# A change to a kernel

A Trainium2 kernel in raw Bass. Each change is traced through the code before it is run; then its result is given, and at the end why.

## The inputs

From the reference program:

~~~python
kernel_name = 'mk_gps_d4_gnn_r16_392c74'
~~~

The reference program's inputs, by name, type and shape:

~~~text
x: float32 [625, 512]
src: int32 [20625]
dst: int32 [20625]
edge_attr_32: float32 [20625, 32]
edge_attr_64: float32 [20625, 64]
edge_type_6: int32 [20625]
node_vec1: float32 [625, 1]
L0_gnn_Wq: float32 [512, 512]
L0_gnn_Wk: float32 [512, 512]
L0_gnn_Wv: float32 [512, 512]
L0_gnn_Wo: float32 [512, 512]
L0_gnn_ln1_g: float32 [512]
L0_gnn_ln1_b: float32 [512]
L0_gnn_ln2_g: float32 [512]
L0_gnn_ln2_b: float32 [512]
L0_gnn_W1: float32 [512, 128]
L0_gnn_b1: float32 [128]
L0_gnn_W2: float32 [128, 512]
L0_gnn_b2: float32 [512]
L0_mix_Wq: float32 [512, 512]
L0_mix_bq: float32 [512]
L0_mix_Wk: float32 [512, 512]
L0_mix_bk: float32 [512]
L0_mix_Wv: float32 [512, 512]
L0_mix_bv: float32 [512]
L0_mix_Wp: float32 [512, 512]
L0_mix_bp: float32 [512]
L0_mix_gamma_q: float32 [1]
L0_mix_beta_q: float32 [1]
L0_mix_gamma_k: float32 [1]
L0_mix_beta_k: float32 [1]
L0_mix_qG1: float32 [64, 64]
L0_mix_qG2: float32 [64, 64]
L0_mix_kG1: float32 [64, 64]
L0_mix_kG2: float32 [64, 64]
L0_ffn_Wg: float32 [512, 8]
L0_ffn_bg: float32 [8]
L0_ffn_W1: float32 [8, 512, 512]
L0_ffn_b1: float32 [8, 512]
L0_ffn_W2: float32 [8, 512, 512]
L0_ffn_b2: float32 [8, 512]
L1_gnn_f_w1: float32 [64, 16]
L1_gnn_f_b1: float32 [16]
L1_gnn_f_w2: float32 [16, 16]
L1_gnn_f_b2: float32 [16]
L1_gnn_s1_w: float32 [4, 16, 512]
L1_gnn_s1_b: float32 [4, 512]
L1_gnn_b1_w: float32 [4, 16, 512]
L1_gnn_b1_b: float32 [4, 512]
L1_gnn_wq: float32 [4, 512, 512]
L1_gnn_bq: float32 [4, 512]
L1_gnn_wk: float32 [4, 512, 512]
L1_gnn_bk: float32 [4, 512]
L1_gnn_wv: float32 [4, 512, 512]
L1_gnn_bv: float32 [4, 512]
L1_gnn_wo: float32 [4, 512, 512]
L1_gnn_bo: float32 [4, 512]
L1_gnn_s2_w: float32 [4, 16, 512]
L1_gnn_s2_b: float32 [4, 512]
L1_gnn_b2_w: float32 [4, 16, 512]
L1_gnn_b2_b: float32 [4, 512]
L1_gnn_m_w1: float32 [4, 512, 512]
L1_gnn_m_b1: float32 [4, 512]
L1_gnn_m_w2: float32 [4, 512, 512]
L1_gnn_m_b2: float32 [4, 512]
L1_mix_qkv_w: float32 [1536, 512]
L1_mix_qkv_b: float32 [1536]
L1_mix_out_w: float32 [512, 512]
L1_mix_out_b: float32 [512]
L1_mix_ln_gamma: float32 [512]
L1_mix_ln_beta: float32 [512]
L1_ffn_gate_w: float32 [8, 512]
L1_ffn_w1: float32 [8, 1024, 512]
L1_ffn_w2: float32 [8, 512, 1024]
L1_ffn_sg_gate: float32 [1024, 512]
L1_ffn_sg_up: float32 [1024, 512]
L1_ffn_sg_down: float32 [512, 1024]
L2_gnn_W_edge: float32 [96, 512]
L2_gnn_b_edge: float32 [512]
L2_gnn_W1: float32 [512, 512]
L2_gnn_b1: float32 [512]
L2_gnn_W2: float32 [512, 512]
L2_gnn_b2: float32 [512]
L2_mix_w_qkv: float32 [1536, 512]
L2_mix_w_proj: float32 [512, 512]
L2_mix_b_proj: float32 [512]
L2_ffn_w_gate: float32 [1408, 512]
L2_ffn_w_up: float32 [1408, 512]
L2_ffn_w_down: float32 [512, 1408]
L3_gnn_W_lower: float32 [512, 128]
L3_gnn_b_lower: float32 [128]
L3_gnn_W1: float32 [6, 128, 128]
L3_gnn_b1: float32 [128]
L3_gnn_W2: float32 [6, 128, 128]
L3_gnn_b2: float32 [128]
L3_gnn_W3: float32 [6, 128, 128]
L3_gnn_b3: float32 [128]
L3_gnn_W_upper: float32 [128, 512]
L3_gnn_b_upper: float32 [512]
L3_gnn_W_skip: float32 [512, 512]
L3_gnn_b_skip: float32 [512]
L3_mix_W_qkv: float32 [1536, 512]
L3_mix_W_out: float32 [512, 512]
L3_mix_b_out: float32 [512]
L3_ffn_pos_w: float32 [512, 1, 3]
L3_ffn_pos_b: float32 [512]
L3_ffn_qkv_w: float32 [1536, 512]
L3_ffn_qkv_b: float32 [1536]
L3_ffn_wo_w: float32 [512, 512]
L3_ffn_wo_b: float32 [512]
~~~

## The kernel

This version passes the check below. Parts that the changes do not touch are left out, as marked.

~~~python
from contextlib import ExitStack, contextmanager
import numpy as np
import concourse.bass as bass
from concourse import mybir
ALU = mybir.AluOpType
ACT = mybir.ActivationFunctionType
AX = mybir.AxisListType
F32 = mybir.dt.float32
F16 = mybir.dt.float16
BF16 = mybir.dt.bfloat16
I32 = mybir.dt.int32
U32 = mybir.dt.uint32
N = 625
D = 512
R = 125
NT = N // R
KB = D // 128
NP = N + 1
HALF = NP // 2
E = 20625
NCH = E // R
CPI = 5
FPI = 15
EF = 97
NREL = 6
WD = 32
NW = -(-N // WD)
WC = NREL * WD
WS = NT * WC
GC = 3
NG = NCH // GC
GW = 5
FAR = 64
TB = 2560
VS = 520
UC = 2048
RING = 8
NEXP = 8
H1B = 8
SUMS = 35
FB = 11
NBLK = 4
MASKED = -1.0e30
LEAST = -3.0e38
LN_EPS = 1.0e-5
TAU = 2 * np.pi
TAU_A = 6.28125
TAU_B = float(np.float32(TAU - TAU_A).view(np.int32) // 4096 * 4096 and
              (np.float32(TAU - TAU_A).view(np.int32) // 4096 * 4096).astype(np.int32).view(np.float32))
TAU_C = float(TAU - TAU_A - TAU_B)
ROUND = 1.5 * 2 ** 23
RINGS = {f"unit_full{s}": 16 for s in range(RING)} | {f"unit_free{s}": 1 for s in range(RING)}
def each(name, per, count):
    return {f"{name}{i}": per for i in range(count)}
# ... lines 55 to 61 stand in the diff
    "expert1": {k: 2 * v for k, v in RINGS.items()} | each("filled", 16, 2) | each("drained", 16, 2)
               | each("bank_filled", 5, 4) | each("bank_drained", 5, 4),
    "block": RINGS | each("filled", 31, 2) | each("drained", 31, 2)
             | each("bank_filled", 9, 4) | each("bank_drained", 9, 4)
             | dict(arrived=24, dve_step=40, pool_step=2, var_ready=2, rstd_ready=2,
                    max_ready=20, exp_done=20),
}
class Counts:
    def __init__(self):
        self.k, self.loops, self.slot, self.bank, self.unit = {}, [], 0, 0, 0
    def at(self, sem, k):
        for reg, per in self.loops:
            if per.get(sem.name, 0):
                k = reg * per[sem.name] + k
        return k
    def now(self, sem):
        return self.at(sem, self.k.get(sem.name, 0))
    def next(self, sem, by=1):
        self.k[sem.name] = self.k.get(sem.name, 0) + by
        return self.now(sem)
@contextmanager
def repeat(eng, c, name, times):
    with eng.Fori(0, times) as i:
        began = dict(c.k)
        c.loops.append((i, LOOPS[name]))
        yield i
        for sem, k in list(c.k.items()):
            by = k - began.get(sem, 0)
            if by:
                assert LOOPS[name].get(sem) == by, (name, sem, by, LOOPS[name].get(sem))
                c.k[sem] = k + (times - 1) * by
        c.loops.pop()
def gps_network(nc, t, out, n_units, stop=None):
    rel_dram = nc.dram_tensor("relation_counts", (NW, R, WS), F32, kind="Internal").ap()
    with ExitStack() as ctx:
        def sb(name, cols, dt=F32):
            return ctx.enter_context(nc.sbuf_tensor(name, [128, cols], dt))
        def sem(name):
            return ctx.enter_context(nc.semaphore(name))
        ring = sb("ring", RING * UC)
        X, XN, G, XT = sb("X", TB), sb("XN", TB), sb("G", TB), sb("XT", TB)
        arena = sb("arena", 4 * TB + NT * VS)
        biases = sb("biases", 2 * NT * NP)
# ... lines 105 to 117 left out
        mx, nm = sb("mx", 4), sb("nm", 4)
        Z, rz = sb("Z", 16), sb("rz", 16)
        top, topi, topf = sb("top", 8 * NT), sb("topi", 8 * NT, U32), sb("topf", 8 * NT)
        wts, comb = sb("wts", 4 * NT), sb("comb", 8 * NT)
        kept = sb("kept", 600)
        emb, cond = sb("emb", NP), sb("cond", NP)
        def rows(buf, cols=D):
            return buf[:, 0:NT * cols].rearrange("p (r d) -> p r d", r=NT)
        def trans(buf, blocks=KB):
            return buf[:, 0:blocks * NP].rearrange("p (k n) -> p k n", k=blocks)
        Q0, K0, V0, A0, Y0 = (arena[:, a:b] for a, b in
                              ((0, TB), (TB, 2 * TB), (2 * TB, 2 * TB + NT * VS),
                               (2 * TB + NT * VS, 3 * TB + NT * VS), (3 * TB + NT * VS, 4 * TB + NT * VS)))
        Xr, XNr, Gr, XTt = rows(X), rows(XN), rows(G), trans(XT)
        QT, KT, YT, Ar = trans(Q0), trans(K0), trans(Y0), rows(A0)
        Kr, V = rows(K0), V0.rearrange("p (r d) -> p r d", r=NT)
        HT = arena[:, 0:FB * NP].rearrange("p (k n) -> p k n", k=FB)
        REL = arena[:, 0:NT * 768].rearrange("p (r d) -> p r d", r=NT)
        TOTW = arena[:, 0:NT * NW * WD].rearrange("p (r n) -> p r n", r=NT)
        TOT = TOTW[:, :, 0:NP]
        CNT = arena[:, NT * NW * WD:NT * NW * WD + NT * NP].rearrange("p (r n) -> p r n", r=NT)
        onehots = arena[:, 2 * NT * NW * WD:2 * NT * NW * WD + NT * NP]
        OH = onehots[:, 0:GC * NP // 2].bitcast(BF16).rearrange("p (b n) -> p b n", b=GC)
        OK = onehots[:, GC * NP // 2:GC * (NP + WC) // 2].bitcast(BF16).rearrange("p (b n) -> p b n", b=GC)
        OHF = onehots[:, 0:CPI * NP // 2].bitcast(BF16).rearrange("p (b n) -> p b n", b=CPI)
        at = 2 * NT * NW * WD + CPI * NP // 2
        parts = arena[:, at:at + (3 * CPI * 3 * EF + 1) // 2 + 1].bitcast(BF16)[:, 0:3 * CPI * 3 * EF]
        FP = parts.rearrange("p (b j a e) -> p b j a e", b=3, j=CPI, a=3)
# ... lines 146 to 151 stand in the diff
        stage = biases[:, 0:2 * WS].rearrange("p (b q t d) -> p b q t d", b=2, q=NT, t=NREL)
        B0 = biases[:, 0:NT * NP].rearrange("p (r n) -> p r n", r=NT)
        B1 = biases[:, NT * NP:2 * NT * NP].rearrange("p (r n) -> p r n", r=NT)
        loads = [arena[:, NT * 768:NT * 768 + GW * WS], biases[:, 0:GW * WS]]
        CR = [l.rearrange("p (w q t d) -> p w q t d", w=GW, q=NT, t=NREL) for l in loads]
        Pv = P[:, :].rearrange("p (b n) -> p b n", b=2)
        TMP = Pv
        P3 = biases[:, 0:3 * NP].rearrange("p (b n) -> p b n", b=3)
        left = G[:, 0:3 * NP].rearrange("p (b n) -> p b n", b=3)
        PTv = PT[:, :].rearrange("p (b j n) -> p b j n", b=2, j=NT)
        KVv = KV[:, :].rearrange("p (j d) -> p j d", j=4)
        PS = ctx.enter_context(nc.psum_tensor("PS", [128, 8, 512], F32))
        consts_landed = sem("consts_landed")
        unit_full = [sem(f"unit_full{s}") for s in range(RING)]
        unit_free = [sem(f"unit_free{s}") for s in range(RING)]
        filled = [sem(f"filled{s}") for s in range(2)]
        drained = [sem(f"drained{s}") for s in range(2)]
        bank_filled = [sem(f"bank_filled{s}") for s in range(4)]
        bank_drained = [sem(f"bank_drained{s}") for s in range(4)]
        arrived = sem("arrived")
        dve_step, act_step, pool_step = sem("dve_step"), sem("act_step"), sem("pool_step")
        var_ready, rstd_ready, rows_ready = sem("var_ready"), sem("rstd_ready"), sem("rows_ready")
        max_ready, exp_done, masked = sem("max_ready"), sem("exp_done"), sem("masked")
        spans_ready, spans_turned = sem("spans_ready"), sem("spans_turned")
        key_ready = sem("key_ready")
        onehot_ready = sem("onehot_ready")
        onehot_used = [sem(f"onehot_used{j}") for j in range(GC)]
        window_filled = [sem(f"window_filled{b}") for b in range(2)]
        window_read = [sem(f"window_read{b}") for b in range(2)]
# ... lines 181 to 187 stand in the diff
        elu_neg, elu_exp = sem("elu_neg"), sem("elu_exp")
        z_ready = sem("z_ready")
        abs_ready, scaled, quantised = sem("abs_ready"), sem("scaled"), sem("quantised")
        rel_landed = [sem("rel_landed0"), sem("rel_landed1")]
        passed = sem("passed")
        out_stored = sem("out_stored")
        CONSTS = 16 * 7
        def anchor(e):
            e.sem_inc(passed, 1)
        def meet(e, c):
            if c.loops:
                anchor(e)
            e.drain().then_inc(arrived, 1)
            e.wait_ge(arrived, c.next(arrived, 4))
            anchor(e)
        def slot_ap(s, p=128):
            return PS[0:p, 2 * s:2 * s + 2, 0:HALF]
        def scores_ap(s):
            return PS[0:R, 2 * s:2 * s + 2, :].rearrange("p b n -> p (b n)")[:, 0:N]
        def take_slot(pe, c):
            s = c.slot % 2
            c.slot += 1
            pe.wait_ge(drained[s], c.now(filled[s]))
            c.next(filled[s])
            c.next(drained[s])
            return s
        def take_bank(pe, c):
            b = c.bank % 4
            c.bank += 1
            pe.wait_ge(bank_drained[b], c.now(bank_filled[b]))
# ... lines 218 to 253 left out
        def release(e, s):
            e.sem_inc(unit_free[s], 1)
# ... lines 256 to 282 left out
        def pe_attend(pe, c, heads, dh, chosen):
# ... lines 284 to 293 left out
            def turn(i):
# ... lines 295 to 300 left out
                return b, c.now(filled[b])
# ... lines 302 to 322 left out
        def pe_attend_top(pe, c, heads, dh):
            for what, i in top_order(NT * heads):
# ... lines 325 to 341 left out
                pe.wait_ge(drained[b], c.now(filled[b]))
# ... lines 343 to 347 left out
        def pe_linear_attend(pe, c, krows):
# ... lines 349 to 354 left out
            for b in range(4):
                pe.wait_ge(bank_drained[b], c.now(bank_drained[b]))
# ... lines 357 to 362 left out
        def act_drain_T(act, c, dst, func, outs, bias=None, scale=None, freed=None, func_per=None):
            for o in range(outs):
                s = await_slot(act, c)
                if freed is not None and o == outs - 1:
                    release(act, freed)
                more = {}
                if bias is not None:
                    more["bias"] = bias(o)
                if scale is not None:
# ... lines 372 to 375 left out
        def act_drain_transposed(act, c, dst, bias=None):
            for r in range(NT):
                b = await_bank(act, c)
                src = PS[:, 4 + b, 0:KB * R].rearrange("p (k n) -> p k n", k=KB)
                if bias is None:
                    act.activation(dst[:, :, r * R:(r + 1) * R], src, ACT.Copy).then_inc(bank_drained[b], 1)
                else:
                    for k in range(KB):
                        ins = act.activation(dst[:, k, r * R:(r + 1) * R], src[:, k, :], ACT.Identity, bias=bias(k))
                    ins.then_inc(bank_drained[b], 1)
        def act_attend(act, c, heads, summed):
            total = NT * heads
            def exps(i):
# ... lines 389 to 391 left out
                more = dict(accum_out=Z[0:R, r % 2 * 8 + h:r % 2 * 8 + h + 1]) if summed else {}
# ... lines 393 to 398 left out
            for i in range(total):
                s = await_slot(act, c)
                act.activation(PTv[0:R, i % 2, 0:3, :], PS[0:R, 2 * s, 0:3 * R].rearrange("p (j n) -> p j n", j=3),
                               ACT.Copy)
                act.activation(PTv[0:R, i % 2, 3:5, :], PS[0:R, 2 * s + 1, 0:2 * R].rearrange("p (j n) -> p j n", j=2),
                               ACT.Copy).then_inc(drained[s], 1)
# ... lines 405 to 407 left out
        def act_attend_top(act, c, heads, scale):
# ... lines 409 to 414 left out
            for what, i in top_order(NT * heads):
# ... lines 416 to 423 left out
                act.activation(PTv[0:R, i % 2, 0:3, :], PS[0:R, 2 * s, 0:3 * R].rearrange("p (j n) -> p j n", j=3),
                               ACT.Copy)
                act.activation(PTv[0:R, i % 2, 3:5, :], PS[0:R, 2 * s + 1, 0:2 * R].rearrange("p (j n) -> p j n", j=2),
                               ACT.Copy).then_inc(drained[s], 1)
                if ahead:
                    exps()
        def act_linear_attend(act, c, scale):
            for j in range(4):
                b = await_bank(act, c)
                act.activation(KVv[0:64, j, 0:65], PS[0:64, 4 + b, 0:65], ACT.Copy, scale=scale)
                act.activation(KVv[64:128, j, 65:130], PS[64:128, 4 + b, 65:130], ACT.Copy,
                               scale=scale).then_inc(bank_drained[b], 1)
            pass_slots(c, NT)
        def dve_norm(v, c, src, dst, gain=None, shift=None, cond=False, signal=None, stats=True):
# ... lines 438 to 440 left out
            v.wait_ge(dve_step, c.now(dve_step))
            anchor(v)
            for r in range(NT):
                ins = v.bn_aggr(mv[0:R, 2 * r:2 * r + 2], st[0:R, 6 * r:6 * r + 6])
            ins.then_inc(var_ready, 1)
            c.next(var_ready)
            v.wait_ge(rstd_ready, c.next(rstd_ready))
            for r in range(NT):
                ins = v.tensor_scalar(dst[0:R, r, :], src[0:R, r, :], mv[0:R, 2 * r:2 * r + 1], rs[0:R, r:r + 1],
                                      ALU.subtract, ALU.mult)
                if gain is None and not cond:
                    ins.then_inc(rows_ready, 1)
                    k = c.next(rows_ready)
                else:
                    ins.then_inc(dve_step, 1)
                    k = c.next(dve_step)
            if gain is not None:
# ... lines 458 to 475 left out
        def pool_rstd(g, c):
            g.wait_ge(var_ready, c.next(var_ready))
            anchor(g)
            g.tensor_scalar(rs[0:R, :], mv[0:R, :].rearrange("p (r a) -> p r a", a=2)[:, :, 1], LN_EPS, None,
                            ALU.add).then_inc(pool_step, 1)
            g.wait_ge(pool_step, c.next(pool_step))
# ... lines 482 to 486 left out
        def dve_drain_rows(v, c, dst, row=None, freed=()):
            for r in range(NT):
# ... lines 489 to 493 left out
                if row is None:
                    ins = v.tensor_copy(dst(r), p)
                else:
                    ins = v.tensor_tensor(dst(r), p, row(r), ALU.add)
                ins.then_inc(bank_drained[b], 1)
        def tile_of(buf):
            return lambda r: buf[0:R, r, :]
        def await_own_banks(e, c):
            for b in range(4):
                e.wait_ge(bank_drained[b], c.now(bank_drained[b]))
        def await_own_slots(e, c):
            for s in range(2):
                e.wait_ge(drained[s], c.now(drained[s]))
        def dve_values(v, c, freed, bias=None):
            for r in range(NT):
# ... lines 509 to 513 left out
                if bias is None:
                    ins = v.tensor_copy(dst, src)
                else:
                    ins = v.tensor_tensor(dst, src, bias.rearrange("p (h d) -> p h d", d=64), ALU.add)
                ins.then_inc(bank_drained[b], 1)
        def dve_accumulate(v, c, dst, freed, row=None, stats=False):
# ... lines 520 to 523 left out
            for r in range(NT + 1):
# ... lines 525 to 531 left out
                if r > 0:
                    v.wait_ge(*written)
                    anchor(v)
                    v.bn_stats(st[0:R, 6 * (r - 1):6 * r], dst[0:R, r - 1, :]).then_inc(dve_step, 1)
                    c.next(dve_step)
                if r < NT:
                    written = bank_drained[b], c.now(bank_drained[b])
        def dve_attend(v, c, heads, dh, bias, scale):
            total = NT * heads
            def score(i):
                r, h = divmod(i, heads)
                s = await_slot(v, c)
                anchor(v)
# ... lines 545 to 547 left out
                v.wait_ge(drained[s], c.now(drained[s]))
# ... lines 549 to 573 left out
        def dve_linear_attend(v, c, guard):
            pass_banks(c, 4)
            for r in range(NT):
# ... lines 577 to 579 left out
                if guard is not None:
# ... lines 581 to 585 left out
                    v.wait_ge(dve_step, c.now(dve_step))
                    v.reciprocal(rz[0:R, z0:z0 + 8], rz[0:R, z0:z0 + 8]).then_inc(dve_step, 1)
                    v.wait_ge(dve_step, c.next(dve_step))
                for b in range(2):
                    dst = Ar[0:R, r, b * 256:(b + 1) * 256].rearrange("p (h d) -> p h d", d=64)
                    if guard is None:
                        ins = v.tensor_copy(dst, pairs[b][:, :, 0:64])
                    else:
                        ins = v.tensor_tensor(dst, pairs[b][:, :, 0:64],
                                              rz[0:R, z0 + 4 * b:z0 + 4 * b + 4].unsqueeze(2).to_broadcast([R, 4, 64]),
                                              ALU.mult)
                ins.then_inc(drained[s], 1)
# ... lines 598 to 606 left out
        def dve_gate(v, c, row=None):
# ... lines 608 to 611 left out
            if row is None:
# ... lines 613 to 616 left out
            v.wait_ge(bank_drained[b], c.now(bank_drained[b]))
# ... lines 618 to 620 left out
            v.wait_ge(dve_step, c.now(dve_step))
            for r in range(NT):
                ins = v.max_index(topi[0:R, 8 * r:8 * r + 8], top[0:R, 8 * r:8 * r + 8], logits[:, 8 * r:8 * r + 8])
            topv = top[0:R, :].rearrange("p (r e) -> p r e", e=8)
            w = wts[0:R, :].rearrange("p (a r) -> p a r", a=4)
            v.tensor_tensor(w[:, 0, :], topv[:, :, 1], topv[:, :, 0], ALU.subtract).then_inc(elu_neg, 1)
            c.next(elu_neg)
            v.wait_ge(elu_neg, c.now(elu_neg))
# ... lines 629 to 643 left out
            v.wait_ge(dve_step, c.now(dve_step))
# ... lines 645 to 656 left out
        def dve_expert(v, c, weight, freed):
            for r in range(NT):
# ... lines 659 to 667 left out
                anchor(v)
                v.scalar_tensor_tensor(out=Xr[0:R, r, :], in0=PS[0:R, 4 + b, :], scalar=weight(r),
                                       in1=Xr[0:R, r, :], op0=ALU.mult, op1=ALU.add).then_inc(bank_drained[b], 1)
        def dve_gated(v, c, blocks, freed):
            for o in blocks:
                g = c.slot % 2
                pass_slots(c, 1)
                v.wait_ge(drained[g], c.now(drained[g]))
# ... lines 676 to 680 left out
        def dve_embedding(v, c, s):
            def settle(ins):
                ins.then_inc(dve_step, 1)
# ... lines 684 to 696 left out
        def dve_attend_top(v, c, heads, dh, scale):
            total = NT * heads
            def settle(ins):
                ins.then_inc(dve_step, 1)
                v.wait_ge(dve_step, c.next(dve_step))
            def score(i):
                s = await_slot(v, c)
                scores, rest, most = scores_ap(s), left[0:R, i % 3, 0:N], top[0:R, i % 2 * 16:i % 2 * 16 + 16]
                settle(v.max(most[:, 0:8], scores))
                settle(v.match_replace(rest, most[:, 0:8], scores, LEAST))
                v.tensor_scalar(nm[0:R, i % 4:i % 4 + 1], most[:, 0:1], -scale, None, ALU.mult).then_inc(max_ready, 1)
                settle(v.max(most[:, 8:16], rest))
                settle(v.match_replace(rest, most[:, 8:16], rest, LEAST))
                return s, c.now(drained[s])
            def select(i):
# ... lines 712 to 714 left out
                v.scalar_tensor_tensor(out=P3[0:R, i % 3, 0:N], in0=left[0:R, i % 3, 0:N], scalar=0.5 * LEAST,
# ... lines 716 to 728 left out
            v.wait_ge(masked, c.now(masked))
# ... lines 730 to 740 left out
            i = 0
            us = [x % RING for x in range(c.unit - 9, c.unit)]
            for u, s in enumerate(us):
                for k in range(KB if u < 8 else 3):
                    i += 1
                    g.wait_ge(scaled, i)
                    at = i % 2 * 512
                    g.tensor_tensor(U(s, k * D, (k + 1) * D), SG[:, at:at + 512], QZ[:, at:at + 512],
                                    ALU.mult).then_inc(quantised, 1)
        def window_range(e, w):
            first, past, off = (e.value_load(ranges[0:1, bass.ds(w + k * NW, 1)], min_val=lo, max_val=hi)
                                for k, lo, hi in ((0, 0, NG - 1), (1, 1, NG), (2, FAR - NG, FAR + NW * NG)))
            return first, past, off
        combv = comb[:, 0:8 * NT].rearrange("p (r e) -> p r e", e=8)
        AB, SG = G[:, 0:1024], G[:, 1024:2048]
        SC, QZ = A0[:, 0:1024], A0[:, 1024:2048]
        def load_order(l):
            return (2, 3, 0, 1) if l % 2 else (0, 1, 2, 3)
        stages = ["edges", "l0a", "l0f", "l1a", "l1f", "l2a", "l2f", "l3a", "l3f"]
        def on(stage):
            return stop is None or stages.index(stage) <= stages.index(stop)
        block = ctx.enter_context(nc.Block())
        @block.sync
        def _(sp):
            for dst, src in ((ident[:, :], t["ident"]), (iota[0:R, :], t["iota"]), (iota8[:, :], t["iota8"]),
                             (edges_i[0:R, :], t["edges"]), (Xr[0:R, :, :], t["x"].rearrange("(r p) d -> p r d", p=R)),
                             (emb[0:64, 0:N], t["noise"]), (spans[:, :], t["spans"])):
# ... lines 768 to 773 stand in the diff
                      sp.wait_ge(unit_free[s], i)
                      sp.dma_start(U(s), t["units"][i * RING + s]).then_inc(unit_full[s], 16)
            for s in range(n_units % RING if n_units >= RING else 0):
                sp.wait_ge(unit_free[s], n_units // RING)
                sp.dma_start(U(s), t["units"][n_units // RING * RING + s]).then_inc(unit_full[s], 16)
            sp.wait_ge(out_stored, 16)
        @block.gpsimd
        def _(g):
            c = Counts()
            g.memset(XT[:, :], 0.0)
            g.memset(arena[:, 2 * TB:], 0.0)
            g.wait_ge(consts_landed, CONSTS)
            meet(g, c)
            for buf in (P, PT, KV, AGT):
                g.memset(buf[:, :], 0.0)
            g.memset(ones[:, :], 1.0)
            g.memset(cond[:, :], 1.0)
            g.memset(hf[:, :], -0.5)
            for b in range(2):
                g.sem_inc(window_added[b], 1)
                c.next(window_added[b])
                c.next(window_read[b])
            with repeat(g, c, "window", NW // 2) as i:
                for b in range(2):
                    g.wait_ge(window_read[b], c.next(window_read[b]))
                    anchor(g)
                    dst = TOTW[0:R, :, bass.ds((i * 2 + b) * WD, WD)]
                    for k in range(1, NREL):
                        ins = g.tensor_tensor(dst, stage[0:R, b, :, 0, :] if k == 1 else dst,
                                              stage[0:R, b, :, k, :], ALU.add)
                        if k < NREL - 1:
                            ins.then_inc(pool_step, 1)
                            g.wait_ge(pool_step, c.next(pool_step))
                            anchor(g)
# ... lines 808 to 828 stand in the diff
            meet(g, c)
            def ones_column():
                g.memset(V[0:R, :, :].rearrange("p r (h d) -> p (r h) d", d=65)[:, :, 64:65], 1.0)
            def settle(ins):
                ins.then_inc(pool_step, 1)
                g.wait_ge(pool_step, c.next(pool_step))
            def add_rows(dst, row):
                for r in range(NT):
                    ins = g.tensor_tensor(dst[0:R, r, :], dst[0:R, r, :], row(r), ALU.add)
                settle(ins)
            def linear_mix(more=()):
                ones_column()
                for row in more:
                    add_rows(Xr, row)
                meet(g, c)
                meet(g, c)
                meet(g, c)
                meet(g, c)
            if on("l0a"):
                pool_rstd(g, c)
                meet(g, c)
                pass_units(c, 2)
                meet(g, c)
                meet(g, c)
                pool_rstd(g, c)
                pool_rstd(g, c)
                meet(g, c)
                pass_units(c, 4)
# ... lines 857 to 867 left out
            if on("l1a"):
# ... lines 869 to 872 left out
                with repeat(g, c, "block", NBLK):
# ... lines 874 to 936 left out
        def _(pe):
            c = Counts()
# ... lines 939 to 950 left out
                mm = pe.matmul(PS[0:1, 2, k * NW:(k + 1) * NW], found[0:NW, 140 + k:141 + k], rhs, start=True, stop=True)
            mm.then_inc(spans_turned, 1)
            pe.wait_ge(spans_ready, 4)
            for j in range(GC):
                pe.sem_inc(onehot_used[j], FAR + 1)
            for b in range(2):
                c.next(window_read[b])
            with repeat(pe, c, "window", NW // 2) as i:
                for b in range(2):
                    pe.wait_ge(window_read[b], c.now(window_read[b]))
                    c.next(window_read[b])
                    for q in range(3):
                        pe.matmul(PS[0:R, 3 * b + q, 0:2 * WC], zeros[0:R, 0:R], zeros[0:R, 0:2 * WC],
                                  start=True, stop=True)
                    first, past, off = window_range(pe, i * 2 + b)
                    with pe.Fori(first, past) as group:
                        for j in range(GC):
                            pe.wait_ge(onehot_ready, (group + off) * GC + (j + 1))
                            for q in range(NT):
                                mm = pe.matmul(PS[0:R, 3 * b + q // 2, q % 2 * WC:q % 2 * WC + WC],
                                               OH[0:R, j, q * R:(q + 1) * R], OK[0:R, j, :], start=False, stop=False,
                                               skip_group_check=True)
                            mm.then_inc(onehot_used[j], 1)
                    pe.drain().then_inc(window_filled[b], 1)
                    c.next(window_filled[b])
            meet(pe, c)
            for q in range(NT):
                pe.matmul(PS[0:R, q, 0:3 * EF], zeros[0:R, 0:R], zeros[0:R, 0:3 * EF], start=True, stop=True)
# ... lines 979 to 984 stand in the diff
                    for j in range(CPI):
                        pe.wait_ge(feat_onehot_ready, c.next(feat_onehot_ready))
                        for q in range(NT):
                            mm = pe.matmul(PS[0:R, q, 0:3 * EF], OHF[0:R, j, q * R:(q + 1) * R],
                                           FP[0:R, b, j, :, :].rearrange("p a e -> p (a e)"), start=False, stop=False,
                                           skip_group_check=True)
                        used = feat_used[j] if j < CPI - 1 else fe_used[b]
                        mm.then_inc(used, 1)
                        c.next(used)
            meet(pe, c)
            meet(pe, c)
            b = take_slot(pe, c)
            for j in range(NT):
                mm = pe.transpose(PS[0:EF, 2 * b + j // 3, j % 3 * R:(j % 3 + 1) * R], rest[0:R, j * EF:(j + 1) * EF],
                                  ident[0:R, 0:R])
            mm.then_inc(filled[b], 1)
            for r in range(NT):
                b = take_slot(pe, c)
                for j in range(NT):
                    mm = pe.transpose(PS[0:R, 2 * b + j // 3, j % 3 * R:(j % 3 + 1) * R],
                                      CNT[0:R, j, r * R:(r + 1) * R], ident[0:R, 0:R])
                mm.then_inc(filled[b], 1)
            meet(pe, c)
            def norm_T(src=XNr):
                pe_transpose_rows(pe, c, src)
            def linear_mix(krows):
                meet(pe, c)
# ... lines 1012 to 1067 left out
            if on("l0f"):
# ... lines 1069 to 1085 left out
                with repeat(pe, c, "expert0", 2):
# ... lines 1087 to 1093 left out
            if on("l1a"):
# ... lines 1095 to 1111 left out
                with repeat(pe, c, "block", NBLK):
# ... lines 1113 to 1138 left out
                    pe.sem_inc(bank_filled[b], 1)
# ... lines 1140 to 1150 left out
            if on("l1f"):
# ... lines 1152 to 1157 left out
                with repeat(pe, c, "expert1", 2):
# ... lines 1159 to 1217 left out
            if on("l3a"):
# ... lines 1219 to 1223 left out
                for l in range(3):
# ... lines 1225 to 1243 left out
                    for b in range(4):
                        pe.wait_ge(bank_drained[b], c.now(bank_drained[b]))
                await_own_slots(pe, c)
                pe_project_rows(pe, c, [(sbb, 1)], YT, nk=1, wo=768)
                s = unit(pe, c)
                pe_project_rows(pe, c, [(s, KB)], XTt)
                meet(pe, c)
                release(pe, sa)
                release(pe, sbb)
                release(pe, sc)
                qkv(XTt, True)
                linear_mix(Kr)
            if on("l3f"):
                norm_T()
                sd = unit(pe, c)
                meet(pe, c)
                meet(pe, c)
                qkv(YT, False)
                pe_attend_top(pe, c, 8, 64)
                meet(pe, c)
                pe_transpose_rows(pe, c, Ar, signalled=False)
                await_own_banks(pe, c)
                s = unit(pe, c)
                pe_project_rows(pe, c, [(s, KB)], YT)
                meet(pe, c)
        @block.scalar
        def _(act):
# ... lines 1271 to 1279 stand in the diff
                c.next(window_read[b])
                c.next(window_stored[b], 16)
                c.next(window_added[b])
            with repeat(act, c, "window", NW // 2) as i:
                for b in range(2):
                    act.wait_ge(window_stored[b], c.now(window_stored[b]))
                    act.wait_ge(window_added[b], c.now(window_added[b]))
                    act.wait_ge(window_filled[b], c.next(window_filled[b]))
                    c.next(window_added[b])
                    for q in range(3):
                        n = min(2, NT - 2 * q)
                        ins = act.activation(
                            stage[0:R, b, 2 * q:2 * q + n, :, :].rearrange("p q t d -> p q d t"),
                            PS[0:R, 3 * b + q, 0:n * WC].rearrange("p (q d t) -> p q d t", q=n, t=NREL), ACT.Copy)
                    ins.then_inc(window_read[b], 1)
                    act.wait_ge(window_read[b], c.next(window_read[b]))
                    act.dma_start(rel_dram[bass.ds(i * 2 + b, 1)].rearrange("w p c -> p (w c)"),
# ... lines 1297 to 1309 stand in the diff
            act.wait_ge(elu_neg, c.next(elu_neg))
            act.activation(CNT[0:R, :, :], CNT[0:R, :, :], ACT.Ln).then_inc(elu_exp, 1)
            c.next(elu_exp)
            meet(act, c)
            s = await_slot(act, c)
            act.activation(AGT[0:EF, 0:3 * R], PS[0:EF, 2 * s, 0:3 * R], ACT.Copy)
            act.activation(AGT[0:EF, 3 * R:N], PS[0:EF, 2 * s + 1, 0:2 * R], ACT.Copy).then_inc(drained[s], 1)
            for r in range(NT):
                s = await_slot(act, c)
                act.activation(B0[0:R, r, 0:3 * R], PS[0:R, 2 * s, 0:3 * R], ACT.Copy)
                act.activation(B0[0:R, r, 3 * R:N], PS[0:R, 2 * s + 1, 0:2 * R], ACT.Copy).then_inc(drained[s], 1)
            meet(act, c)
            def norm_T(dst=XTt):
                act_drain_transposed(act, c, dst)
            def column(s, at):
                return lambda o: U(s, at + o, at + o + 1)
            def qkv(krow, qbias=None, kbias=None, scale=(None, None)):
                f = ACT.Copy if qbias is None else ACT.Identity
                s = unit(act, c)
                act_drain_T(act, c, halves(QT), f, KB, bias=qbias, scale=scale[0], freed=s)
                s = unit(act, c)
                if krow:
                    pass_banks(c, NT)
                else:
                    act_drain_T(act, c, halves(KT), f, KB, bias=kbias, scale=scale[1], freed=s)
                pass_units(c, 1)
                pass_banks(c, NT)
                meet(act, c)
            def linear_mix(scale=1.0):
                meet(act, c)
                act_linear_attend(act, c, scale)
# ... lines 1341 to 1348 left out
            if on("l0a"):
# ... lines 1350 to 1367 left out
                for j in range(KB):
                    s = await_slot(act, c)
                    act.activation(TMP[:, j % 2, :].rearrange("p (h n) -> p h n", h=2), slot_ap(s),
                                   ACT.Copy).then_inc(drained[s], 1)
                    pass_slots(c, 1)
                    act.wait_ge(drained[1 - s], c.now(drained[1 - s]))
                    act.activation(QT[:, j, :], YT[:, j, :], ACT.Square, scale=0.125)
                for r in range(NT):
                    b = await_bank(act, c)
                    act.activation(TMP[0:R, r % 2, 0:D], PS[0:R, 4 + b, :], ACT.Copy).then_inc(bank_drained[b], 1)
                    pass_banks(c, 1)
                    act.wait_ge(bank_drained[(b + 1) % 4], c.now(bank_drained[(b + 1) % 4]))
                    act.activation(Gr[0:R, r, :], Ar[0:R, r, :], ACT.Square, scale=0.125)
                linear_mix()
            if on("l0f"):
# ... lines 1383 to 1386 left out
                act.activation(kept[:, 0:32], U(sd, 40, 72), ACT.Copy)
# ... lines 1388 to 1390 left out
                act.activation(Pv[0:8, 0, 0:3 * R], PS[0:8, 2 * s, 0:3 * R], ACT.Copy)
                act.activation(Pv[0:8, 0, 3 * R:N], PS[0:8, 2 * s + 1, 0:2 * R], ACT.Copy).then_inc(drained[s], 1)
                pass_banks(c, NT)
                meet(act, c)
                with repeat(act, c, "expert0", 2) as i:
# ... lines 1396 to 1402 left out
            if on("l1a"):
# ... lines 1404 to 1416 left out
                with repeat(act, c, "block", NBLK):
# ... lines 1418 to 1437 left out
                    act.sem_inc(bank_drained[b], 1)
# ... lines 1439 to 1445 left out
            if on("l1f"):
# ... lines 1447 to 1452 left out
                with repeat(act, c, "expert1", 2):
# ... lines 1454 to 1466 left out
            if on("l2a"):
# ... lines 1468 to 1471 left out
                act_drain_T(act, c, halves(YT), ACT.Copy, KB)
# ... lines 1473 to 1501 left out
            if on("l3a"):
# ... lines 1503 to 1511 left out
                for l in range(3):
# ... lines 1513 to 1515 left out
                    for j in range(NT):
                        s = await_slot(act, c)
                        act.activation(REL[0:R, j, :].rearrange("p (h n) -> p h n", h=2),
                                       PS[0:R, 2 * s:2 * s + 2, 0:384], ACT.Copy).then_inc(drained[s], 1)
# ... lines 1520 to 1549 left out
        def _(v):
            c = Counts()
            v.memset(arena[:, 0:2 * TB], 0.0)
            v.wait_ge(consts_landed, CONSTS)
            for a in range(3):
                v.tensor_copy(edges_f[0:R, a, :], edges_i[0:R, a * NCH:(a + 1) * NCH])
            meet(v, c)
            def step(ins):
                ins.then_inc(dve_step, 1)
# ... lines 1559 to 1579 left out
            v.tensor_tensor(steps, past, first, ALU.subtract).then_inc(spans_ready, 1)
# ... lines 1581 to 1583 left out
            step(v.scalar_tensor_tensor(out=row[:, 2 * NW:3 * NW], in0=row[:, 2 * NW:3 * NW], scalar=float(FAR),
                                        in1=row[:, 0:NW], op0=ALU.add, op1=ALU.subtract))
            v.tensor_copy(ranges[0:1, :], row).then_inc(spans_ready, 1)
            v.wait_ge(spans_ready, 4)
            v.sem_inc(onehot_ready, GC * FAR)
            with repeat(v, c, "window", NW // 2) as i:
                for b in range(2):
                    anchor(v)
                    v.tensor_scalar(wkey[0:R, b, :], edges_f[0:R, 2, :], spans[0:R, bass.ds(2 * NW + i * 2 + b, 1)],
                                    None, ALU.subtract).then_inc(key_ready, 1)
                    v.wait_ge(key_ready, c.next(key_ready))
                    anchor(v)
                    first, past, off = window_range(v, i * 2 + b)
                    with v.Fori(first, past) as group:
                        for j in range(GC):
                            v.wait_ge(onehot_used[j], group + off + 1)
                            anchor(v)
                            v.tensor_scalar(OH[0:R, j, :], iota[0:R, :], edges_f[0:R, 0, bass.ds(group * GC + j, 1)],
                                            None, ALU.is_equal)
                            v.tensor_scalar(OK[0:R, j, :], iota[0:R, 0:WC], wkey[0:R, b, bass.ds(group * GC + j, 1)],
                                            None, ALU.is_equal).then_inc(onehot_ready, 1)
            anchor(v)
            meet(v, c)
            for used in feat_used[0:CPI - 1] + fe_used:
                c.next(used)
            with repeat(v, c, "feature", NCH // FPI) as i:
                for b in range(3):
                    v.wait_ge(feat_landed[b], c.next(feat_landed[b], 16))
                    anchor(v)
                    v.tensor_copy(FP[0:R, b, :, 0, :], FE[0:R, b, :].rearrange("p (j e) -> p j e", j=CPI)
# ... lines 1614 to 1619 stand in the diff
                        else:
                            p = fe_used[(b - 1) % 3]
                            v.wait_ge(p, c.at(p, c.k.get(p.name, 0)))
                            c.next(fe_used[b])
                        anchor(v)
                        v.tensor_scalar(OHF[0:R, j, :], iota[0:R, :], edges_f[0:R, 0, bass.ds(i * FPI + (b * CPI + j), 1)],
                                        None, ALU.is_equal).then_inc(feat_onehot_ready, 1)
                        c.next(feat_onehot_ready)
            meet(v, c)
            v.tensor_reduce(rest[0:R, :].rearrange("p (q e) -> p q e", q=NT),
                            PS[0:R, 0:NT, 0:3 * EF].rearrange("p q (a e) -> p q e a", a=3), AX.X, ALU.add)
            v.tensor_scalar(CNT[0:R, :, :], TOT[0:R, :, :], 1.0, None, ALU.max).then_inc(elu_neg, 1)
            c.next(elu_neg)
            v.tensor_scalar(TOT[0:R, :, :], TOT[0:R, :, :], 1.0, -MASKED, ALU.min, ALU.mult).then_inc(dve_step, 1)
            v.wait_ge(dve_step, c.next(dve_step))
            v.tensor_scalar(TOT[0:R, :, :], TOT[0:R, :, :], MASKED, None, ALU.add).then_inc(dve_step, 1)
            v.wait_ge(dve_step, c.next(dve_step))
            v.wait_ge(elu_exp, c.next(elu_exp))
            v.scalar_tensor_tensor(out=B1[0:R, :, :], in0=CNT[0:R, :, :], scalar=float(np.sqrt(128.0)),
                                   in1=TOT[0:R, :, :], op0=ALU.mult, op1=ALU.add)
            v.scalar_tensor_tensor(out=CNT[0:R, :, :], in0=CNT[0:R, :, :], scalar=8.0,
                                   in1=TOT[0:R, :, :], op0=ALU.mult, op1=ALU.add)
            meet(v, c)
            pass_slots(c, NT + 1)
            meet(v, c)
            def norm_X(stats=False):
                dve_norm(v, c, Xr, XNr, stats=stats)
                pass_banks(c, NT)
            def qkv_tail(krow, kbias=None, vbias=None, values=True):
# ... lines 1649 to 1651 left out
                if krow:
                    row = None if kbias is None else (lambda r: kbias)
# ... lines 1654 to 1659 left out
                else:
                    row = None if vbias is None else (lambda r: vbias)
# ... lines 1662 to 1674 left out
            if on("l0a"):
# ... lines 1676 to 1693 left out
                v.wait_ge(dve_step, c.now(dve_step))
                dve_norm(v, c, Ar, Ar, gain=U(sa, 1024, 1536, R), shift=U(sa, 1536, 2048, R), signal=dve_step)
                v.wait_ge(dve_step, c.now(dve_step))
# ... lines 1697 to 1706 left out
                for j in range(KB):
                    b = c.slot % 2
                    pass_slots(c, 1)
                    v.wait_ge(drained[b], c.now(drained[b]))
# ... lines 1711 to 1713 left out
                for r in range(NT):
                    b = c.bank % 4
                    pass_banks(c, 1)
                    v.wait_ge(bank_drained[b], c.now(bank_drained[b]))
# ... lines 1718 to 1721 left out
            if on("l0f"):
# ... lines 1723 to 1730 left out
                with repeat(v, c, "expert0", 2) as i:
# ... lines 1732 to 1737 left out
            if on("l1a"):
# ... lines 1739 to 1746 left out
                with repeat(v, c, "block", NBLK):
# ... lines 1748 to 1777 left out
            if on("l1f"):
# ... lines 1779 to 1783 left out
                with repeat(v, c, "expert1", 2) as i:
# ... lines 1785 to 1808 left out
            if on("l2f"):
# ... lines 1810 to 1812 left out
                for what, i in quantise_order():
                    if what == "sum":
# ... lines 1815 to 1823 left out
                        v.wait_ge(bank_drained[b], c.now(bank_drained[b]))
# ... lines 1825 to 1832 left out
            if on("l3a"):
# ... lines 1834 to 1839 left out
                for row, free in ((U(sbb, 1280, 1792, R), False), (U(sc, 0, 512, R), True)):
                    s = unit(v, c) if free else None
                    for r in range(NT):
# ... lines 1843 to 1847 left out
                        v.wait_ge(bank_drained[b], c.now(bank_drained[b]))
# ... lines 1849 to 1851 left out
                    v.wait_ge(dve_step, c.now(dve_step))
# ... lines 1853 to 1856 left out
            if on("l3f"):
# ... lines 1858 to 1860 left out
                for k in range(KB):
                    y, x = YT[:, k, 0:N], XTt[:, k, 0:N]
                    w = [U(sd, 512 + 3 * k + j, 513 + 3 * k + j) for j in range(3)]
                    def settle(ins):
                        ins.then_inc(dve_step, 1)
# ... lines 1866 to 1984 left out
def arrays_of(a):
    ids = np.stack([np.asarray(a[n]).reshape(NCH, R).T for n in ("src", "dst", "edge_type_6")], 1)
    feats = np.ones((E, EF), np.float32)
    feats[:, 0:64] = np.asarray(a["edge_attr_64"])
    feats[:, 64:96] = np.asarray(a["edge_attr_32"])
# ... lines 1990 to 1994 left out
    return {
        "x": np.asarray(a["x"]),
        "edges": np.ascontiguousarray(ids.reshape(R, 3 * NCH)),
        "feats": np.ascontiguousarray(feats.reshape(NCH // CPI, CPI, R, EF).transpose(0, 2, 1, 3)
                                      .reshape(NCH // CPI, R, CPI * EF)),
# ... lines 2000 to 2017 left out
~~~

## The check

Each version is built for the chip and then run in the instruction-level simulator with its race detector on. The run must end, and the outputs must be finite and agree with the reference within bounds. A version can fail by a data race, a semaphore race, a deadlock, NaN or inf, wrong values, a read of memory that it has not written, or a refusal by the build. The simulator fills memory that was never written with NaN and refuses most reads of bytes that still belong to an earlier tile.

## Change 1, to the kernel above

~~~diff
--- before.py
+++ after.py
@@ -55,7 +55,7 @@
 LOOPS = {
     "window": each("window_filled", 1, 2) | each("window_read", 1, 2) | each("window_stored", 16, 2)
               | each("window_added", 1, 2) | dict(key_ready=2, pool_step=2 * (NREL - 2)),
-    "feature": dict(feat_onehot_ready=FPI, feat_first=3, feat_split=3, pool_step=6) | each("feat_landed", 16, 3)
+    "feature": dict(feat_onehot_ready=FPI, feat_first=3, feat_left=3, feat_second=3, feat_split=3) | each("feat_landed", 16, 3)
                | each("feat_used", FPI // CPI, CPI - 1) | each("fe_used", 1, 3),
     "expert0": RINGS | each("filled", 8, 2) | each("drained", 8, 2) | each("bank_filled", 5, 4)
                | each("bank_drained", 5, 4),
@@ -146,6 +146,7 @@
         at += (3 * CPI * 3 * EF + 1) // 2 + 1
         FE = arena[:, at:at + 3 * CPI * EF].rearrange("p (b n) -> p b n", b=3)
         rest = arena[:, at + 3 * CPI * EF:at + 4 * CPI * EF]
+        left_over = rest[0:R, :].rearrange("p (j e) -> p j e", j=CPI)
         edges_i = G[:, 0:3 * NCH].bitcast(I32)
         edges_f = G[:, 3 * NCH:6 * NCH].rearrange("p (a c) -> p a c", a=3)
         wkey = G[:, 6 * NCH:8 * NCH].rearrange("p (b c) -> p b c", b=2)
@@ -181,7 +182,8 @@
         window_stored = [sem(f"window_stored{b}") for b in range(2)]
         window_added = [sem(f"window_added{b}") for b in range(2)]
         feat_landed = [sem(f"feat_landed{b}") for b in range(3)]
-        feat_first, feat_split = sem("feat_first"), sem("feat_split")
+        feat_first, feat_left, feat_second, feat_split = (
+            sem(name) for name in ("feat_first", "feat_left", "feat_second", "feat_split"))
         feat_onehot_ready = sem("feat_onehot_ready")
         feat_used = [sem(f"feat_used{j}") for j in range(CPI)]
         fe_used = [sem(f"fe_used{b}") for b in range(3)]
@@ -768,6 +770,15 @@
                 sp.dma_start(dst, src).then_inc(consts_landed, 16)
             for s in range(min(RING, n_units)):
                 sp.dma_start(U(s), t["units"][s]).then_inc(unit_full[s], 16)
+            c = Counts()
+            sp.wait_ge(arrived, 4)
+            for b in range(3):
+                sp.dma_start(FE[0:R, b, :], t["feats"][b]).then_inc(feat_landed[b], 16)
+                c.next(fe_used[b])
+            with repeat(sp, c, "feature", NCH // FPI - 1) as i:
+                for b in range(3):
+                    sp.wait_ge(fe_used[b], c.next(fe_used[b]))
+                    sp.dma_start(FE[0:R, b, :], t["feats"][i * 3 + (3 + b)]).then_inc(feat_landed[b], 16)
             if n_units >= 2 * RING:
               with sp.Fori(1, n_units // RING) as i:
                 for s in range(RING):
@@ -808,21 +819,17 @@
                     ins.then_inc(window_added[b], 1)
                     c.next(window_added[b])
             meet(g, c)
-            left = rest[0:R, :].rearrange("p (j e) -> p j e", j=CPI)
+            g.sem_inc(feat_split, 1)
+            c.next(feat_split)
             with repeat(g, c, "feature", NCH // FPI):
                 for b in range(3):
-                    x = FE[0:R, b, :].rearrange("p (j e) -> p j e", j=CPI)
                     g.wait_ge(feat_first, c.next(feat_first))
-                    for out_, a, of, sem_ in ((left, 0, x, pool_step), (None, 1, left, pool_step),
-                                              (FP[0:R, b, :, 2, :], 1, left, feat_split)):
-                        anchor(g)
-                        if out_ is None:
-                            ins = g.tensor_copy(FP[0:R, b, :, 1, :], of)
-                        else:
-                            ins = g.tensor_tensor(out_, of, FP[0:R, b, :, a, :], ALU.subtract)
-                        ins.then_inc(sem_, 1)
-                        g.wait_ge(sem_, c.next(sem_))
-            anchor(g)
+                    g.wait_ge(feat_split, c.now(feat_split))
+                    c.next(feat_split)
+                    anchor(g)
+                    g.tensor_tensor(left_over, FE[0:R, b, :].rearrange("p (j e) -> p j e", j=CPI),
+                                    FP[0:R, b, :, 0, :], ALU.subtract).then_inc(feat_left, 1)
+                    c.next(feat_left)
             meet(g, c)
             g.memset(B0[0:R, :, N:NP], MASKED)
             meet(g, c)
@@ -979,6 +986,7 @@
             for used in feat_used[0:CPI - 1] + fe_used:
                 pe.sem_inc(used, 1)
                 c.next(used)
+            c.next(feat_split)
             with repeat(pe, c, "feature", NCH // FPI):
                 for b in range(3):
                     pe.wait_ge(feat_split, c.next(feat_split))
@@ -1271,9 +1279,6 @@
             c = Counts()
             act.wait_ge(consts_landed, CONSTS)
             meet(act, c)
-            for b in range(3):
-                act.dma_start(FE[0:R, b, :], t["feats"][b]).then_inc(feat_landed[b], 16)
-                c.next(feat_landed[b], 16)
             for b in range(2):
                 act.sem_inc(window_read[b], 1)
                 act.sem_inc(window_stored[b], 16)
@@ -1297,13 +1302,11 @@
                                   biases[0:R, b * WS:(b + 1) * WS]).then_inc(window_stored[b], 16)
                     c.next(window_stored[b], 16)
             meet(act, c)
-            for used in fe_used:
-                c.next(used)
-            with repeat(act, c, "feature", NCH // FPI - 1) as i:
+            with repeat(act, c, "feature", NCH // FPI):
                 for b in range(3):
-                    act.wait_ge(fe_used[b], c.next(fe_used[b]))
-                    act.dma_start(FE[0:R, b, :], t["feats"][i * 3 + (3 + b)]).then_inc(feat_landed[b], 16)
-                    c.next(feat_landed[b], 16)
+                    act.wait_ge(feat_left, c.next(feat_left))
+                    act.activation(FP[0:R, b, :, 1, :], left_over, ACT.Copy).then_inc(feat_second, 1)
+                    c.next(feat_second)
             meet(act, c)
             for b in range(2):
                 act.wait_ge(window_stored[b], c.now(window_stored[b]))
@@ -1614,6 +1617,12 @@
                                   ).then_inc(feat_first, 1)
                     c.next(feat_first)
                     for j in range(CPI):
+                        if j == 2:
+                            v.wait_ge(feat_second, c.next(feat_second))
+                            anchor(v)
+                            v.tensor_tensor(FP[0:R, b, :, 2, :], left_over, FP[0:R, b, :, 1, :],
+                                            ALU.subtract).then_inc(feat_split, 1)
+                            c.next(feat_split)
                         if j < CPI - 1:
                             v.wait_ge(feat_used[j], c.now(feat_used[j]))
                             c.next(feat_used[j])
~~~

### Trace

1. Hunks in order.
- LOOPS "feature": `pool_step=6` goes; `feat_left=3, feat_second=3` come.
- `left_over`: a `[R, CPI, EF]` view of `rest` in the arena.
- Two new semaphores, `feat_left` and `feat_second`.
- SP: takes the feature loads into `FE`; waits on `arrived` and `fe_used`, increments `feat_landed`.
- Pool: seeds `feat_split` with 1; keeps only the first subtraction, into `left_over`.
- PE: skips one count of `feat_split`.
- ACT: loses the three first loads and the reload loop; gains the copy `left_over` to `FP[..1..]`.
- DVE: at `j == 2`, the second subtraction into `FP[..2..]`.

2. Counting asserts. NCH = 20625/125 = 165, so NCH // FPI = 11 trips of 3 tiles, 33 tiles of CPI = 5.
- Pool per trip: `feat_first` 3, `feat_split` 3, `feat_left` 3.
- ACT: `feat_left` 3, `feat_second` 3.
- DVE: `feat_second` 3, `feat_split` 3, beside the old ones.
- SP: each `fe_used` 1; `feat_landed` is not counted there, so no assert concerns it.
- Pool no longer touches `pool_step` in this loop, and neither its real value nor its count moves. The printed DVE, PE and ACT parts of the feature phase never count `pool_step`.
All agree with the table.

3. SP start. Could a load hit the arena while it is being zeroed? `g.memset(arena[:, 2 * TB:], 0.0)` and DVE's memset precede each engine's first `meet`, whose `e.drain().then_inc(arrived, 1)` posts after the engine is idle. `sp.wait_ge(arrived, 4)` needs all four posts. Could a fifth post stand in for one of the first four? An engine posts its second only after its own `wait_ge(arrived, 4)`, so no. SP makes no post, so the totals of the meets do not move. The order of memset and load is fixed.

4. SP loop. The counter of `fe_used[b]` starts at 1; trip i waits i + 2. PE seeds each with 1, then adds one per tile.
- i = 0, b = 0: waits 2, met after PE's tile 0; loads `feats[3]`.
- i = 5, b = 1: waits 7, met after tile 16; loads `feats[19]`.
- i = 9, b = 2: waits 11, after tile 29; loads `feats[32]`, the last of 33.
DVE waits `feat_landed[b]` at 16(i+1); each buffer has at most one load in flight on its semaphore, since the next load needs PE to have finished a tile that DVE began after the landing. That satisfies the Trainium skill's DMA page, which wants one semaphore per in-flight slot and the full 16.

5. Does a reload overwrite `FE[b]` before its readers end? Readers are DVE's `FP[..0..]` copy and Pool's subtraction. Pool's instruction posts `feat_left`, ACT waits it and posts `feat_second`, DVE waits that and posts `feat_split`, PE waits that before the matmul that posts `fe_used[b]`. DVE's copy ends in `feat_first`, which Pool awaited. Both reads precede the reload.

6. SP queue order. Could the feature loop block unit loads that someone in the feature phase needs? The first min(8, n_units) units are issued before it. Later loads need `unit_free`. The first consumer printed is `pass_units`/`unit` in the "l0a" stage, after the feature meets. No printed feature wait names `unit_full`, so SP is not part of a cycle.

7. `feat_split` has two incrementers: `g.sem_inc(feat_split, 1)` and DVE. Can a wait be met by the wrong one?
- Pool tile 0: waits 1, only its own seed can exist, because DVE's first increment needs `feat_second`, which needs Pool's tile-0 subtraction behind that wait.
- Pool tile 1: waits 2, which is seed plus DVE tile 0.
- Trip 1, b = 0: 3 + 1 = 4, seed plus tiles 0 to 2.
- Tile 32: 30 + 3 = 33, seed plus tiles 0 to 31.
PE skips 1 and waits 2 at tile 0, 34 at tile 32 (30 + 4); the final value is 1 + 33 = 34. Every value has one possible source order.

8. `left_over` has one buffer. Tile n+1's Pool write awaits DVE's completion of tile n's subtraction, and that instruction itself followed ACT's `feat_second`. So both readers of tile n are done. The read in ACT awaits `feat_left`, n+1 increments at tile n; the read in DVE awaits `feat_second`, likewise. Single incrementers, each in lockstep.

9. `FP[b]` reuse, three tiles later. The last of the old readers is PE. DVE's plane 0 write awaits `feat_landed[b]`, whose load awaited `fe_used[b]`. Plane 1 by ACT hangs on `feat_left`, behind Pool, behind `feat_first`, behind that DVE copy. Plane 2 by DVE comes later on the same engine, after `feat_second`. PE's read of all three planes awaits `feat_split`, the end of the chain, which contains `feat_first` and `feat_second`. No plane is unordered.

10. Deadlock. DVE at tile n posts `feat_first`, then j = 0 and 1 wait `feat_used[0]`, `feat_used[1]`, which PE posts in tile n-1 (seeds at tile 0). PE's tile n-1 needs the split of n-1 and its five one-hots. All were issued by DVE before tile n, the last one waiting only on `fe_used` of tile n-2. At j = 2 DVE waits `feat_second`: Pool needs `feat_first` of n (posted) and split of n-1 (posted); ACT needs Pool only. Nobody in that chain needs DVE's later one-hots. DVE's landing wait for tile n needs SP's load behind PE's tile n-3. No cycle appears. The tail: 33 increments of each are consumed and the loops end together.

11. Legality and values. ACT reads fp32 SBUF and writes bf16 SBUF with `ACT.Copy`. DVE's `tensor_tensor` takes fp32 and bf16 inputs from SBUF, both from partition 0, so the two-quadrant hang of the Trainium skill's VectorE page does not apply. Shapes are `[125, 5, 97]` on every operand. The arithmetic is the old one: x - p0, rounded, remainder rounded; only the engines differ, and both compute in fp32. `ACT.Copy` is already used before and after.

12. Neighbours. Pool's removed closing `anchor(g)` followed a wait; the loop now ends in a `tensor_tensor`, then `meet` drains. ACT's loop likewise ends in its activation and drains. `rest` is next written by DVE's `tensor_reduce` after that meet. The removed ACT `c.next(feat_landed..)` and `fe_used` counts went with the removed loads; printed ACT lines use neither afterwards. The first read of `left_over` follows a Pool write of the same view, so no unwritten bytes are read.

13. Weighing. The riskiest access is Pool's overwrite of the single `left_over`, with a seeded two-writer semaphore; `g.wait_ge(feat_split, c.now(feat_split))` closes it, with offset 1 matched by PE's `c.next(feat_split)`. The next is the `FE` load on SP, closed by `sp.wait_ge(arrived, 4)` and the `fe_used` waits. No fault was found, so the forecast is a pass; the residual doubt lies in how the race detector treats SP's lone wait on `arrived`.

Verdict before the run: it passes the check (chance of passing: 92 in 100).

### Result

The version failed with a data race.

~~~text
RaceCondition: Single-core race (core 0)
WRITE(biases) without proper synchronization with prior op READ(biases) that updates window_stored0 to 176, but this WRITE only waited on window_stored0 >= 160. The prior op is SDMA packets on HWDGE queue of Activation (qActDynamicHW) engines 0,1,2,3,4 (#18 on engine 0).
Prior Instruction I-7015 : ACT DMACopy out=[dt.float32@relation_counts_set:R[Activation_tmp_7013][[960, 125], [1, 960]], R64[Activation_bcreg1_lo:Activation_bcreg1_hi]] in=[dt.float32@biases_set:[[6260, 125], [1, 960]], R64[Activation_bcreg1_lo:Activation_bcreg1_hi]] queue=qActDynamicHW mode=Copy oob_is_err=True cce_op=AluOpType.bypass single_packet=False ant_dge_precooked=True  update:S[window_stored0]+=16
Current Instruction I-316 :  PL Memset out=[dt.float32@biases_set+625:[[6260, 125], [626, 5]]] mode=Const constant=4048155338 
~~~

## Trying a fix

The message pairs the Activation queue's store of `stage` to `relation_counts` with Pool's `g.memset(B0[0:R, :, N:NP], MASKED)`. NW = 20 gives ten trips; with the seed of 16, the last store brings `window_stored0` to 176, while ACT's last wait inside the loop reaches 160. ACT waits 176 only after the meet that releases Pool. Columns 625, 1251 and 1877 lie in `stage`, so both buffers are exposed. Previously the feature loads followed the stores on ACT's rings, and their landing ordered those reads before Pool's work. Deleting `act.dma_start(FE[0:R, b, :], t["feats"][i * 3 + (3 + b)])` for SP loads removed that cover. One repair is to put both final store waits before Pool is released; moving ACT's existing waits ahead of the post-feature meet does so and keeps SP's role.

~~~diff
--- before.py
+++ after.py
@@ -1308,7 +1308,7 @@
                     act.activation(FP[0:R, b, :, 1, :], left_over, ACT.Copy).then_inc(feat_second, 1)
                     c.next(feat_second)
-            meet(act, c)
             for b in range(2):
                 act.wait_ge(window_stored[b], c.now(window_stored[b]))
+            meet(act, c)
             act.wait_ge(elu_neg, c.next(elu_neg))
             act.activation(CNT[0:R, :, :], CNT[0:R, :, :], ACT.Ln).then_inc(elu_exp, 1)
~~~

ACT waits for 176 on both `window_stored` semaphores before its drain posts `arrived`, so Pool's memset cannot pass the meet while a store still reads `biases`. No count changes, and the stores depend on nothing after that meet, so no deadlock arises. The other writer of B0 is ACT itself, later. The remaining risk is another ordering that the old ACT loads supplied, or a hidden fault in the new feature chain; none was found in the printed lines. Chance of passing: 91 in 100.

The patched version passed the check.

The pass confirms that awaiting both final stores before ACT's post-feature meet removes the race; the patched version was not run on a chip. This cures the fault, since Pool's memset stands behind that meet, and SP keeps its loads. The meet now holds all four engines for the stores, whereas a wait in Pool alone before the memset would hold only Pool there. "The other writer of B0 is ACT itself" leaves out that `loads[1]` and `P3` view the same bytes.

## Why change 1 failed

Before the change, the feature reloads followed the stores on ACT's queue. Both have 125 partitions, so k = 5 by the Trainium skill's DMA page, on the same engines. Within one ring a later packet's write comes after an earlier packet's read, so DVE's `feat_landed` waits before the meet covered the stores' reads. Nothing orders another queue's loads so; the store's own full count, or that of a later DMA on ACT's queue and the same engines, then has to be awaited. On a chip the order is equally missing, and MASKED could reach `rel_dram`; damage is improbable by timing, not run.

The trace in hindsight. Step 12 is where the trace went wrong, by omission; its sentence holds for the counts alone: "The removed ACT `c.next(feat_landed..)` and `fe_used` counts went with the removed loads". It treated the loads as bookkeeping and never asked which earlier ACT DMAs their landing had covered. It also took `meet` as closing the phase, though `e.drain()` on ACT is not a wait for a DMA's semaphore.

No step visited Pool's `g.memset(B0[0:R, :, N:NP], MASKED)`, printed as context in Pool's hunk, nor the definitions of `stage` and `B0`, both views of `biases` from column 0. The printed `act.wait_ge(window_stored[b], c.now(window_stored[b]))` after the meet was the clue: ACT's waits in the window loop reach only 160, so nothing earlier on ACT had awaited the last stores. The patched version moves just that wait.

Step 13 therefore ends in a false "No fault was found". Its doubt about SP's `arrived` wait was not what failed; nor was the access it called riskiest, Pool's overwrite of `left_over`. The counts in steps 2 to 10 recount correctly.

To carry over. When a change moves DMAs to another engine's queue, list the earlier DMAs on the old queue whose reads the landing of the moved ones had covered, and check that each is still ordered, as by a wait for its own full count, before its source buffer is reused.
